# A change to a kernel

A Trainium2 kernel in raw Bass. Each change is traced through the code before it is run; then its result is given, and at the end why.

## The inputs

The reference program's inputs, by name, type and shape:

~~~text
x: float32 [16, 256, 256]
cond_1024: float32 [16, 256]
L0_cond_weight_matrix: float32 [512, 256]
L0_cond_W_proj: float32 [256, 256]
L0_cond_b_proj: float32 [256]
L0_ffn_w_gate: float32 [768, 256]
L0_ffn_w_up: float32 [768, 256]
L0_ffn_w_down: float32 [256, 768]
L1_cond_W_z: float32 [256, 256]
L1_cond_U_z: float32 [256, 256]
L1_cond_C_z: float32 [256, 256]
L1_cond_b_z: float32 [256]
L1_cond_W_r: float32 [256, 256]
L1_cond_U_r: float32 [256, 256]
L1_cond_C_r: float32 [256, 256]
L1_cond_b_r: float32 [256]
L1_cond_W: float32 [256, 256]
L1_cond_U: float32 [256, 256]
L1_cond_C: float32 [256, 256]
L1_cond_b: float32 [256]
L1_ffn_gate_w: float32 [256, 8]
L1_ffn_c_fc: float32 [8, 256, 1024]
L1_ffn_fc_bias: float32 [8, 1, 1024]
L1_ffn_c_proj: float32 [8, 1024, 256]
L1_ffn_proj_bias: float32 [8, 1, 256]
~~~

## The kernel

This version passes the check below. Parts that the changes do not touch are left out, as marked.

~~~python
from contextlib import ExitStack
import numpy as np
import concourse.bass as bass
from concourse import mybir
F32 = mybir.dt.float32
F16 = mybir.dt.float16
I16 = mybir.dt.int16
U16 = mybir.dt.uint16
U32 = mybir.dt.uint32
ALU = mybir.AluOpType
ACT = mybir.ActivationFunctionType
X = mybir.AxisListType.X
P = 128
BATCH, STEPS, D = 16, 256, 256
N = BATCH * STEPS
K = D // P
F = 768
FO = F // P
BLK = 512
NB = N // BLK
# ... lines 21 to 23 left out
E, TOPK = 8, 2
H = 4 * D
HM = H // P
CAP = int(1.25 * N * TOPK / E)
CT = CAP // P
SLOT_TILES = E * CT
QMAX = 32767.0
TINY = 1e-12
SC = 256.0
# ... lines 33 to 36 left out
C_ID, C_BLESS, C_BSAME, C_TLESS, C_IOTA, C_EIDX, C_EOFF, C_TILE, C_P1, C_DUM, C_END = np.cumsum(
# ... lines 38 to 53 left out
class Chain:
    def __init__(self, eng, sem, base=0):
        self.eng, self.sem, self.base, self.n = eng, sem, base, 0
    def link(self, ins):
        ins.then_inc(self.sem, 1)
        self.n += 1
    def wait(self):
        self.eng.wait_ge(self.sem, self.base + self.n)
# ... lines 62 to 64 left out
class Space:
    def __init__(self, nc, ctx, tag):
        self.nc, self.ctx, self.tag = nc, ctx, tag
    def sb(self, name, shape, dt):
        return self.ctx.enter_context(self.nc.sbuf_tensor(f"{self.tag}_{name}", shape, dt))
    def ps(self, name, shape, dt=F32):
        return self.ctx.enter_context(self.nc.psum_tensor(f"{self.tag}_ps_{name}", shape, dt))
    def sem(self, name):
        return self.ctx.enter_context(self.nc.semaphore(f"{self.tag}_{name}"))
def pair_products(wh, wl, xh, xl):
    return ((wh, xh), (wl, xh), (wh, xl))
def stage_logits(nc, a, keep):
    x0h, x0l, wTh, wTl, scal, cst = keep["x0h"], keep["x0l"], keep["wTh"], keep["wTl"], keep["scal"], keep["cst"]
    with ExitStack() as ctx:
# ... lines 79 to 85 left out
        xin = s.sb("xin", [P, 2, K, BLK], F32)
# ... lines 87 to 96 left out
        d_small, d_w = s.sem("d_small"), s.sem("d_w")
        d_x = [s.sem(f"d_x{i}") for i in range(2)]
        u_mm, u_done, v_mm, v_done = s.sem("u_mm"), s.sem("u_done"), s.sem("v_mm"), s.sem("v_done")
        L_mm, L_read, dq, w_deq = s.sem("L_mm"), s.sem("L_read"), s.sem("dq"), s.sem("w_deq")
        w_tr, w_hi, w_lo = s.sem("w_tr"), s.sem("w_hi"), s.sem("w_lo")
        mx_own, mx_all, sc_own, sc_done = s.sem("mx_own"), s.sem("mx_all"), s.sem("sc_own"), s.sem("sc_done")
        q_done, hi_done, lo_done, pad = s.sem("q_done"), s.sem("hi_done"), s.sem("lo_done"), s.sem("pad")
        NG = WCOLS // BLK
        def source(n):
            if n < 2 * K * FO:
                mat, k, o = n // (K * FO), n % (K * FO) // FO, n % FO
# ... lines 108 to 110 left out
        with nc.Block() as block:
            @block.sync
            def _(sp):
                sp.dma_start(cst[:], a["consts"]).then_inc(d_small, 16)
# ... lines 115 to 118 left out
                xT = a["xT"].rearrange("(k p) n -> p k n", p=P)
                with sp.Fori(0, NB // 2) as i:
                    for par in range(2):
                        sp.wait_ge(L_mm, 2 * i + par + 1)
                        sp.dma_start(xin[:, par], xT[:, :, bass.ds((2 * i + par) * BLK, BLK)]).then_inc(d_x[par], 16)
            @block.scalar
            def _(act):
# ... lines 126 to 136 left out
                act.activation(vT[:], ps_set[:, K * BATCH:2 * K * BATCH], ACT.Copy).then_inc(v_done, 1)
                for g in range(NG):
                    act.wait_ge(w_tr, g + 1)
                    act.activation(wTh[:, g * BLK:(g + 1) * BLK], ps_w[g % 2][:], ACT.Copy).then_inc(w_hi, 1)
                with act.Fori(0, NB) as j:
                    act.wait_ge(q_done, j + 1)
                    act.activation(x0h[:, :, bass.ds(j * BLK, BLK)], q[:],
                                   ACT.Copy).then_inc(hi_done, 1)
            @block.tensor
            def _(pe):
# ... lines 147 to 159 left out
                pe.sem_inc(L_mm, 2)
                with pe.Fori(0, NB // 2) as i2:
                    for par in range(2):
                        pe.wait_ge(d_x[par], 16 * i2 + 16)
                        pe.wait_ge(L_read, 2 * i2 + par + 1)
# ... lines 165 to 170 left out
                for g in range(NG):
                    if g >= 2:
                        pe.wait_ge(w_lo, g - 1)
                    for n in range(4):
                        c0 = source(4 * g + n)
                        i = pe.transpose(ps_w[g % 2][:, n * P:(n + 1) * P], wraw[:, c0:c0 + P], cst[:, C_ID:C_ID + P])
                    i.then_inc(w_tr, 1)
            @block.gpsimd
            def _(pool):
                pool.memset(x0h[:, :, N:N + P], 0.0).then_inc(pad, 1)
                pool.memset(x0l[:, :, N:N + P], 0.0).then_inc(pad, 1)
                pool.wait_ge(mx_own, 1)
                pool.partition_all_reduce(allmax[:, 1:2], allmax[:, 0:1], P, bass.bass_isa.ReduceOp.max).then_inc(mx_all, 1)
                pool.wait_ge(pad, 2)
            @block.vector
            def _(dve):
                c = Chain(dve, dq)
                dve.sem_inc(L_read, 2)
# ... lines 189 to 191 left out
                wide = [P, WCOLS // QBLOCK, QBLOCK]
                c.step(dve.tensor_reduce(wscale[:, 0], w3, X, ALU.max, apply_absolute_value=True))
                c.step(dve.tensor_scalar(wscale[:, 1], wscale[:, 0], 1.0 / 7.0, TINY, ALU.mult, ALU.max))
                c.step(dve.reciprocal(wscale[:, 2], wscale[:, 1]))
                c.step(dve.tensor_scalar(wscale[:, 3], wscale[:, 1], SC, None, ALU.mult))
                c.step(dve.tensor_tensor(w3, w3, wscale[:, 2].unsqueeze(2).to_broadcast(wide), ALU.mult))
                c.step(dve.tensor_scalar(wint[:], wraw[:], 7.0, -8.0, ALU.min, ALU.max))
                dve.tensor_tensor(w3, i3, wscale[:, 3].unsqueeze(2).to_broadcast(wide), ALU.mult).then_inc(w_deq, 1)
                dve.wait_ge(v_done, 1)
                with dve.Fori(0, NB // 2) as i2:
                    for par in range(2):
                        j = 2 * i2 + par
                        dve.wait_ge(L_mm, j + 3)
                        for m in range(K):
                            out = L[:, m, bass.ds(j * BLK, BLK)].rearrange("p (t b) -> p t b", b=BATCH)
                            o = dve.tensor_tensor(out, ps_L[par][m][:].rearrange("p (t b) -> p t b", b=BATCH),
                                                  vT[:, m].unsqueeze(1).to_broadcast([P, BLK // BATCH, BATCH]), ALU.add)
                        o.then_inc(L_read, 1)
                        dve.wait_ge(L_read, j + 3)
                        dve.tensor_reduce(blkmax[:, bass.ds(j, 1)], L[:, :, bass.ds(j * BLK, BLK)], mybir.AxisListType.XY, ALU.max,
                                          apply_absolute_value=True).then_inc(sc_own, 1)
                for g in range(NG):
                    dve.wait_ge(w_hi, g + 1)
                    dve.tensor_tensor(wTl[:, g * BLK:(g + 1) * BLK], ps_w[g % 2][:], wTh[:, g * BLK:(g + 1) * BLK],
                                      ALU.subtract).then_inc(w_lo, 1)
                dve.wait_ge(sc_own, NB)
                dve.tensor_reduce(allmax[:, 0:1], blkmax[:], X, ALU.max).then_inc(mx_own, 1)
                dve.wait_ge(mx_all, 1)
                c = Chain(dve, sc_done)
                c.step(dve.tensor_scalar(scal[:, S_X:S_X + 1], allmax[:, 1:2], 1.0 / QMAX, TINY, ALU.mult, ALU.max))
                c.step(dve.reciprocal(scal[:, S_TMP:S_TMP + 1], scal[:, S_X:S_X + 1]))
                dve.sem_inc(lo_done, 1)
                with dve.Fori(0, NB) as j:
                    dve.wait_ge(lo_done, j + 1)
                    dve.tensor_scalar(q[:], L[:, :, bass.ds(j * BLK, BLK)], scal[:, S_TMP:S_TMP + 1], QMAX, ALU.mult,
                                      ALU.min).then_inc(q_done, 1)
                    dve.wait_ge(hi_done, j + 1)
                    dve.tensor_tensor(x0l[:, :, bass.ds(j * BLK, BLK)], q[:], x0h[:, :, bass.ds(j * BLK, BLK)],
                                      ALU.subtract).then_inc(lo_done, 1)
(S_X, S_TMP, S_PU, S_PG, S_UP, S_GATE, S_CUP, S_CGATE, S_G2, S_C2, S_O, S_CO, S_XU, S_ALLU, S_ALLG, S_US2, S_DN, S_R, S_G65,
 S_MXA, S_MXB, S_END) = range(22)
def column(scal, n):
    return scal[:, n:n + 1]
def stage_gate_up(nc, a, keep):
    x0h, x0l, wTh, wTl, scal = keep["x0h"], keep["x0l"], keep["wTh"], keep["wTl"], keep["scal"]
    qup, R = keep["qup"], keep["R"]
    RING = 6
    with ExitStack() as ctx:
        s = Space(nc, ctx, "gu")
        unitmax = s.sb("unitmax", [P, 2, NB, FO], F32)
        rmax = s.sb("rmax", [P, NB * FO], F32)
# ... lines 243 to 273 stand in the diff
                pool.partition_all_reduce(scal[:, S_ALLU:S_ALLG + 1], scal[:, S_PU:S_PG + 1], P,
                                          bass.bass_isa.ReduceOp.max).then_inc(all_max, 1)
                pool.wait_ge(r_all, 1)
                pool.partition_all_reduce(column(scal, S_MXB), column(scal, S_MXA), P,
# ... lines 278 to 309 stand in the diff
                c.step(dve.tensor_scalar(column(scal, S_XU), column(scal, S_X), 1.0 / SC, None, ALU.mult))
                c.step(dve.tensor_scalar(scal[:, S_UP:S_GATE + 1], scal[:, S_ALLU:S_ALLG + 1], column(scal, S_XU), 1.0 / QMAX,
                                         ALU.mult, ALU.mult))
                c.step(dve.tensor_scalar(scal[:, S_UP:S_GATE + 1], scal[:, S_UP:S_GATE + 1], TINY, None, ALU.max))
# ... lines 314 to 330 stand in the diff
                c.step(dve.tensor_scalar(column(scal, S_G2), column(scal, S_MXB), column(scal, S_G65), 1.0 / QMAX, ALU.mult, ALU.mult))
                c.step(dve.tensor_scalar(column(scal, S_G2), column(scal, S_G2), TINY, None, ALU.max))
                c.step(dve.reciprocal(column(scal, S_R), column(scal, S_G2)))
                c.step(dve.tensor_tensor(column(scal, S_C2), column(scal, S_R), column(scal, S_G65), ALU.mult))
                c.step(dve.tensor_tensor(column(scal, S_US2), column(scal, S_G2), column(scal, S_UP), ALU.mult))
def stage_product(nc, a, keep):
    scal, qup, R = keep["scal"], keep["qup"], keep["R"]
    PIECE = 1536
    NP = FO * N // PIECE
    with ExitStack() as ctx:
        s = Space(nc, ctx, "pr")
        q2 = [s.sb(f"q2{i}", [P, PIECE], I16) for i in range(2)]
        pmax = s.sb("pmax", [P, NP], F32)
        q2_done, p_done, pm, all_own, all_max, v_sc = (s.sem(n) for n in ("q2_done", "p_done", "pm", "all_own", "all_max", "v_sc"))
        Rf = R[:].rearrange("p o n -> p (o n)")
        uf = qup[:].rearrange("p o n -> p (o n)")
        with nc.Block() as block:
            @block.scalar
            def _(act):
                with act.Fori(0, NP // 2) as i:
                    for par in range(2):
                        n = 2 * i + par
                        act.wait_ge(p_done, n + 1)
                        act.activation(q2[par][:], Rf[:, bass.ds(n * PIECE, PIECE)], ACT.Copy,
                                       scale=column(scal, S_C2)).then_inc(q2_done, 1)
            @block.gpsimd
            def _(pool):
                pool.wait_ge(all_own, 1)
                pool.partition_all_reduce(column(scal, S_MXB), column(scal, S_MXA), P,
                                          bass.bass_isa.ReduceOp.max).then_inc(all_max, 1)
            @block.vector
            def _(dve):
                dve.sem_inc(p_done, 2)
                with dve.Fori(0, NP // 2) as i:
                    for par in range(2):
                        n = 2 * i + par
                        cols = bass.ds(n * PIECE, PIECE)
                        dve.wait_ge(q2_done, n + 1)
                        dve.tensor_tensor(Rf[:, cols], q2[par][:], uf[:, cols], ALU.mult).then_inc(p_done, 1)
                        dve.wait_ge(p_done, n + 3)
                        dve.tensor_reduce(pmax[:, bass.ds(n, 1)], Rf[:, cols], X, ALU.max, apply_absolute_value=True).then_inc(pm, 1)
                dve.wait_ge(pm, NP)
                dve.tensor_reduce(column(scal, S_MXA), pmax[:], X, ALU.max).then_inc(all_own, 1)
                dve.wait_ge(all_max, 1)
                c = Chain(dve, v_sc)
                c.step(dve.tensor_scalar(column(scal, S_O), column(scal, S_MXB), column(scal, S_US2), 1.0 / QMAX, ALU.mult, ALU.mult))
                c.step(dve.tensor_scalar(column(scal, S_O), column(scal, S_O), TINY, None, ALU.max))
                c.step(dve.reciprocal(column(scal, S_R), column(scal, S_O)))
                c.step(dve.tensor_tensor(column(scal, S_CO), column(scal, S_R), column(scal, S_US2), ALU.mult))
                c.step(dve.tensor_scalar(column(scal, S_DN), column(scal, S_O), 1.0 / SC, None, ALU.mult))
def stage_down(nc, a, keep):
    x1h, x1l, wTh, wTl, scal, R, cst = (keep[n] for n in ("x0h", "x0l", "wTh", "wTl", "scal", "R", "cst"))
    D0 = 2 * K * F
# ... lines 384 to 476 stand in the diff
    table = keep["table"]
    G = 3
    R_, Z_, C_ = range(G)
    NC2 = NT // 2
    with ExitStack() as ctx:
        s = Space(nc, ctx, "gru")
        condT = s.sb("condT", [P, K, BATCH], F32)
        raw = s.sb("raw", [P, 2, G, K, D], F32)
        cond_w = s.sb("cond_w", [P, G, K, D], F32)
        bias = s.sb("bias", [P, G * K], F32)
        gwraw = s.sb("gwraw", [P, K, E], F32)
        wh, wl = s.sb("wh", [P, 2, G, K, D], F16), s.sb("wl", [P, 2, G, K, D], F16)
        gwh, gwl = s.sb("gwh", [P, K, E], F16), s.sb("gwl", [P, K, E], F16)
        idh, idsc = s.sb("idh", [P, P], F16), s.sb("idsc", [P, P], F16)
        vf = s.sb("vf", [P, G * K, BATCH], F32)
        vh, vl = s.sb("vh", [P, G * K, BATCH], F16), s.sb("vl", [P, G * K, BATCH], F16)
        xc = [s.sb(f"xc{p}", [P, 2, K, P], F16) for p in range(2)]
        hh = [s.sb(f"hh{p}", [P, K, P], F16) for p in range(2)]
        hl = [s.sb(f"hl{p}", [P, K, P], F16) for p in range(2)]
        Hf = s.sb("Hf", [P, K, BATCH], F32)
        r, z, th, rv, zc, av, mv = (s.sb(n, [P, K, BATCH], F32) for n in ("r", "z", "th", "rv", "zc", "av", "mv"))
        rhh, rhl = s.sb("rhh", [P, K, BATCH], F16), s.sb("rhl", [P, K, BATCH], F16)
        rows = [s.sb(f"rows{p}", [P, 2 * D], F16) for p in range(2)]
        psg = [[s.ps(f"g{g}{p}", [P, BLK]) for p in range(2)] for g in range(G)]
        ps_t = s.ps("t", [P, 2 * BLK], F16)
        ps_l = s.ps("l", [P, BLK])
        d_in, d_tab, rows_free = s.sem("d_in"), s.sem("d_tab"), s.sem("rows_free")
        v_mm, setup, xc_ready, proj_done = s.sem("v_mm"), s.sem("setup"), s.sem("xc_ready"), s.sem("proj_done")
        r_mm, z_mm, c_mm, r_done, z_done, t_done = (s.sem(n) for n in ("r_mm", "z_mm", "c_mm", "r_done", "z_done", "t_done"))
        rh_hi, rh_lo, h_hi, h_lo, dv = (s.sem(n) for n in ("rh_hi", "rh_lo", "h_hi", "h_lo", "dv"))
        tile_mm, lg_read, row_done, init = s.sem("tile_mm"), s.sem("lg_read"), s.sem("row_done"), s.sem("init")
        def cols(step):
            return slice(step * BATCH, (step + 1) * BATCH)
        with nc.Block() as block:
            @block.sync
            def _(sp):
                sp.dma_start(condT[:], a["condT"].rearrange("(k p) b -> p k b", p=P)).then_inc(d_in, 16)
                sp.dma_start(bias[:], a["b_gru"]).then_inc(d_in, 16)
                sp.dma_start(gwraw[:], a["gate_w"].rearrange("(k p) e -> p k e", p=P)).then_inc(d_in, 16)
                for g in range(G):
                    sp.dma_start(cond_w[:, g], a["C_gru"][g].rearrange("(k p) n -> p k n", p=P)).then_inc(d_in, 16)
                    sp.dma_start(raw[:, 0, g], a["U_gru"][g].rearrange("(k p) n -> p k n", p=P)).then_inc(d_in, 16)
                    sp.dma_start(raw[:, 1, g], a["W_gru"][g].rearrange("(k p) n -> p k n", p=P)).then_inc(d_in, 16)
                sp.sem_inc(rows_free, 2)
                with sp.Fori(0, NC2) as i:
                    for par in range(2):
                        c = 2 * i + par
                        sp.wait_ge(row_done, c + 2)
                        sp.dma_start(table[bass.ds(c * P, P), 0:2 * D], rows[par][:].bitcast(U16)).then_inc(d_tab, 16)
                        sp.wait_ge(d_tab, 16 * c + 16)
                        sp.sem_inc(rows_free, 1)
                sp.wait_ge(row_done, NT + 2)
                sp.dma_start(table[NT * P:(NT + 1) * P, 0:2 * D], rows[0][:].bitcast(U16)).then_inc(d_tab, 16)
                sp.wait_ge(d_tab, 16 * (NT + 1))
            @block.gpsimd
            def _(pool):
                def fetch(c, par):
                    pool.tensor_copy(xc[par][:, 0], x1h[:, :, bass.ds(c * P, P)])
                    pool.tensor_copy(xc[par][:, 1], x1l[:, :, bass.ds(c * P, P)]).then_inc(xc_ready, 1)
                fetch(0, 0)
                with pool.Fori(0, NC2) as i:
# ... lines 538 to 542 left out
            def _(pe):
                def share_of_x(par, lo, hi):
                    n = 0
                    for g in range(G):
                        for m in range(K):
                            out = psg[g][par][:, m * P:(m + 1) * P]
                            ms = slice(m * P, (m + 1) * P)
                            todo = [(w, x) for k in range(K) for w, x in
                                    pair_products(wh[:, 1, g, k, ms], wl[:, 1, g, k, ms], xc[par][:, 0, k], xc[par][:, 1, k])]
                            for v in (vh, vl):
                                todo.append((idsc[:], v[:, g * K + m].unsqueeze(1).to_broadcast([P, TILE_STEPS, BATCH])))
                            for j, (w, x) in enumerate(todo):
                                if lo <= n < hi:
                                    o = out.rearrange("p (t b) -> p t b", b=BATCH) if j >= 3 * K else out
                                    ins = pe.matmul(o, w, x, start=(m == 0 and j == 0), stop=True, skip_group_check=True)
                                n += 1
                    if hi == n:
                        ins.then_inc(proj_done, 1)
                def recurrence(g, par, step, high, low, low_ready):
# ... lines 562 to 569 left out
                    for m in range(K):
                        for k in range(K):
                            ins = pe.matmul(outs[m], wh[:, 0, g, k, m * P:(m + 1) * P], low(k), start=False, stop=True,
                                            skip_group_check=True)
                    return ins
                def finished_tile(par):
# ... lines 576 to 579 left out
                    for k in range(K):
                        for h, w in ((hh, gwh), (hl, gwh), (hh, gwl)):
                            ins = pe.matmul(ps_l[:, 0:E], h[par][:, k], w[:, k], start=(n == 0), stop=(n == 3 * K - 1))
                            n += 1
                    ins.then_inc(tile_mm, 1)
                pe.wait_ge(d_in, 192)
                for g in range(G):
                    for m in range(K):
                        for k in range(K):
                            c0 = (g * K + m) * BATCH
                            ins = pe.matmul(ps_l[:, c0:c0 + BATCH], cond_w[:, g, k, m * P:(m + 1) * P], condT[:, k],
                                            start=(k == 0), stop=(k == K - 1))
                ins.then_inc(v_mm, 1)
                pe.wait_ge(setup, 1)
                pe.sem_inc(proj_done, 1)
# ... lines 595 to 624 left out
            def _(act):
# ... lines 626 to 629 left out
                act.sem_inc(row_done, 1)
                with act.Fori(0, NC2) as i:
                    for par in range(2):
                        c = 2 * i + par
                        for st in range(TILE_STEPS):
                            t = TILE_STEPS * c + st
                            act.wait_ge(r_mm, t + 1)
                            act.activation(r[:], gate(R_, par, st), ACT.Sigmoid, scale=INV2).then_inc(r_done, 1)
                            act.wait_ge(z_mm, t + 1)
                            act.activation(z[:], gate(Z_, par, st), ACT.Sigmoid, scale=INV2).then_inc(z_done, 1)
# ... lines 640 to 647 left out
                            act.activation(th[:], gate(C_, par, st), ACT.Tanh, scale=INV2).then_inc(t_done, 1)
# ... lines 649 to 654 left out
            def _(dve):
# ... lines 656 to 674 left out
                dve.tensor_tensor(vl[:], vf[:], vh[:], ALU.subtract).then_inc(setup, 1)
                dve.sem_inc(h_hi, 1)
                dve.sem_inc(h_lo, 1)
                dve.sem_inc(lg_read, 1)
                def logits(c):
                    dve.wait_ge(tile_mm, c + 1)
                    dve.tensor_scalar(Lg[:, bass.ds(c, 1)], ps_l[:, 0:E].unsqueeze(1), INV2, None, ALU.mult).then_inc(lg_read, 1)
                with dve.Fori(0, NC2) as i:
                    for par in range(2):
                        c = 2 * i + par
                        for st in range(TILE_STEPS):
# ... lines 686 to 690 left out
                            dve.tensor_tensor(rhl[:], rv[:], rhh[:], ALU.subtract).then_inc(rh_lo, 1)
                            dve.wait_ge(z_done, t + 1)
                            dve.tensor_scalar(zc[:], z[:], -1.0, 1.0, ALU.mult, ALU.add).then_inc(dv, 1)
# ... lines 694 to 701 left out
                            dve.tensor_tensor(hh[par][:, :, cols(st)], mv[:], av[:], ALU.add).then_inc(h_hi, 1)
                            dve.tensor_tensor(Hf[:], mv[:], av[:], ALU.add).then_inc(dv, 1)
# ... lines 704 to 708 left out
def stage_route(nc, a, keep):
    cst, Lg, table, gidx, sidx = keep["cst"], keep["Lg"], keep["table"], keep["gidx"], keep["sidx"]
# ... lines 711 to 713 left out
    with ExitStack() as ctx:
# ... lines 715 to 735 left out
        ch, exp_in, exp_done, prob_ready, d_prob = (s.sem(n) for n in ("ch", "exp_in", "exp_done", "prob_ready", "d_prob"))
        count_in, ranked, ones_ready, ones_used = (s.sem(n) for n in ("count_in", "ranked", "ones_ready", "ones_used"))
# ... lines 738 to 740 left out
        with nc.Block() as block:
            @block.sync
            def _(sp):
                sp.wait_ge(prob_ready, 1)
                sp.dma_start(table[P:, 2 * D:].rearrange("(i p) c -> p i c", p=P), prob2[:].bitcast(U16)).then_inc(d_prob, 16)
# ... lines 746 to 751 left out
            def _(pe):
# ... lines 753 to 762 left out
                for b in range(NQ // QB):
                    pe.wait_ge(ones_ready, b + 1)
                    for q in range(QB):
                        ins = pe.matmul(ps_i[:, 0:2 * SLOT_TILES], onelo[b % 2][:, q], val[b % 2][:, q].rearrange("p a n -> p (a n)"),
                                        start=(b == 0 and q == 0), stop=(b == NQ // QB - 1 and q == QB - 1))
                    ins.then_inc(ones_used, 1)
            @block.vector
            def _(dve):
# ... lines 771 to 787 left out
                dve.tensor_tensor(pr[:, 0], best[:, 1], best[:, 0], ALU.subtract).then_inc(exp_in, 1)
# ... lines 789 to 798 left out
                dve.sem_inc(count_in, 1)
# ... lines 800 to 805 left out
                dve.tensor_tensor(prob2[:], prob[:], eq[:], ALU.add).then_inc(prob_ready, 1)
# ... lines 807 to 820 left out
                for b in range(NQ // QB):
# ... lines 822 to 833 left out
                    dve.sem_inc(ones_ready, 1)
# ... lines 835 to 842 left out
def stage_experts(nc, a, keep):
    table, gidx, sidx, cst, out = keep["table"], keep["gidx"], keep["sidx"], keep["cst"], a["out"]
    GROUPS = [(0, 4), (4, 4), (8, CT - 8)]
    RFC, RG, RY = 4, 3, 4
    UNITS = len(GROUPS) * HM
    with ExitStack() as ctx:
# ... lines 849 to 869 left out
        d_b, d_w, d_s = s.sem("d_b"), s.sem("d_w"), s.sem("d_s")
        d_g = [s.sem(f"d_g{p}") for p in range(2)]
        idx_in, w_hi, w_lo, xt_mm, xt_done = (s.sem(n) for n in ("idx_in", "w_hi", "w_lo", "xt_mm", "xt_done"))
        fc_mm, gel_done, g_hi, g_lo, y_mm, y1_done, y_done, idr, stored, fb_in, w_in = (
            s.sem(n) for n in ("fc_mm", "gel_done", "g_hi", "g_lo", "y_mm", "y1_done", "y_done", "idr", "stored", "fb_in", "w_in"))
        def order(T, fc, proj):
            T(0), T(1), fc(0), T(2), fc(1), proj(0), fc(2), proj(1), proj(2)
        with nc.Block() as block:
            @block.sync
            def _(sp):
                sp.dma_start(fcb[:], a["fc_bias"]).then_inc(d_b, 16)
                sp.dma_start(pjb[:], a["proj_bias"].partition_broadcast(P)).then_inc(d_b, 16)
                with sp.Fori(0, E + 1) as e:
                    sp.wait_ge(w_lo, 2 * e + 1)
                    sp.dma_start(wst[0][:], a["c_fc"][bass.ds(e % E, 1)].squeeze(0).rearrange("(k p) n -> p k n", p=P)).then_inc(d_w, 16)
                    sp.dma_start(wst[1][:], a["c_proj"][bass.ds(e % E, 1)].squeeze(0).rearrange("(k p) n -> p k n", p=P)).then_inc(d_w, 16)
            @block.gpsimd
            def _(pool):
                def gathers(e, p):
                    n = e % E * CT
                    pool.tensor_copy(gi[p][:], gidx[:, bass.ds(n, CT)]).then_inc(idx_in, 1)
                    pool.tensor_copy(si[p][:], sidx[:, bass.ds(n, CT)]).then_inc(idx_in, 1)
                    pool.wait_ge(idx_in, 2 * e + 2)
                    pool.tensor_copy(fb[p][:], fcb[:, bass.ds(e % E * HM, HM)]).then_inc(fb_in, 1)
# ... lines 894 to 897 left out
                def scatters(e, p):
                    for t in range(CT):
                        n = e * CT + t
                        pool.wait_ge(y_done, n + 3)
                        pool.sem_inc(stored, 1)
                        pool.indirect_dma_start(out=out, out_offset=bass.IndirectOffsetOnAxis(ap=si[p][:, t:t + 1], axis=0),
                                                in_=y[(p * CT + t) % RY][:], in_offset=None, compute_op=ALU.add).then_inc(d_s, 16)
                        pool.wait_ge(d_s, 16 * n + 16)
                def weights(e, visit, p):
                    pool.wait_ge(d_g[p], 16 * CT * visit)
                    pool.tensor_copy(weight[p][:], got[p][:, :, 2 * D:].bitcast(F32)[:, :, bass.ds(e % E, 1)]).then_inc(w_in, 1)
                pool.wait_ge(d_b, 32)
                pool.sem_inc(stored, RY - 1)
# ... lines 911 to 919 left out
            def _(pe):
                pe.sem_inc(y_mm, CT + 1)
                pe.wait_ge(idr, 1)
                with pe.Fori(0, E // 2) as i:
                    for p in range(2):
                        e = 2 * i + p
                        def T(g):
# ... lines 927 to 929 left out
                            for t in range(t0, t0 + nt):
                                pe.wait_ge(xt_done, CT * e + t + 1)
                                for j in range(2 * K):
                                    ins = pe.transpose(ps_x[t % 2][:, j * P:(j + 1) * P], got[p][:, t, j * P:(j + 1) * P].bitcast(F16), idh[:])
                                ins.then_inc(xt_mm, 1)
                        def fc(g):
# ... lines 936 to 939 left out
                            cols = slice(t0 * P, (t0 + nt) * P)
                            for m in range(HM):
                                u = g * HM + m
                                pe.wait_ge(gel_done, UNITS * e + u + 1)
                                ms, n = slice(m * P, (m + 1) * P), 0
                                for k in range(K):
                                    for w, x in pair_products(wh[p][0][:, k, ms], wl[p][0][:, k, ms], xg[:, 0, k, cols], xg[:, 1, k, cols]):
                                        ins = pe.matmul(ps_f[u % RFC][:, 0:nt * P], w, x, start=(n == 0), stop=(n == 3 * K - 1))
                                        n += 1
                                ins.then_inc(fc_mm, 1)
                        def proj(g):
                            t0, nt = GROUPS[g]
                            gb = (p + g) % 2
                            pe.wait_ge(g_lo, UNITS * e + (g + 1) * HM + RG)
                            for t in range(t0, t0 + nt):
                                pe.wait_ge(y1_done, CT * e + t + 1)
                                cs, n = slice((t - t0) * P, (t - t0 + 1) * P), 0
                                for k in range(HM):
                                    for x, w in ((Gh, wh), (Gl, wh), (Gh, wl)):
                                        ins = pe.matmul(ps_y[t % 2][:, 0:D], x[gb][:, k, cs], w[p][1][:, k], start=(n == 0),
                                                        stop=(n == 3 * HM - 1))
                                        n += 1
                                ins.then_inc(y_mm, 1)
                        order(T, fc, proj)
            @block.scalar
            def _(act):
                def split_high(e, p):
                    act.wait_ge(d_w, 32 * e + 32)
                    act.wait_ge(y_mm, CT * e + 1)
                    for j in range(2):
                        act.activation(wh[p][j][:], wst[j][:], ACT.Copy, scale=SC).then_inc(w_hi, 1)
                act.sem_inc(gel_done, RFC)
                act.sem_inc(y_done, 2)
                act.wait_ge(d_b, 32)
                split_high(0, 0)
                with act.Fori(0, E // 2) as i:
                    for p in range(2):
                        e = 2 * i + p
                        def fc(g):
# ... lines 979 to 981 left out
                            for m in range(HM):
                                u = g * HM + m
                                act.wait_ge(fc_mm, UNITS * e + u + 1)
                                act.wait_ge(g_lo, UNITS * e + u + 1)
# ... lines 986 to 989 left out
                        def proj(g):
# ... lines 991 to 993 left out
                            for t in range(t0, t0 + nt):
                                act.wait_ge(y1_done, CT * e + t + 3)
                                act.wait_ge(stored, CT * e + t + 1)
                                act.activation(y[(p * CT + t) % RY][:], y1[t % 2][:], ACT.Copy,
                                               scale=weight[p][:, t]).then_inc(y_done, 1)
                        order(lambda g: None, fc, proj)
            @block.vector
            def _(dve):
                def split_low(e, p):
                    for j in range(2):
                        dve.wait_ge(w_hi, 2 * e + j + 1)
                        flat = [x[:].rearrange("p a b -> p (a b)") for x in (wl[p][j], wst[j], wh[p][j])]
                        dve.scalar_tensor_tensor(out=flat[0], in0=flat[1], scalar=SC, in1=flat[2], op0=ALU.mult,
                                                 op1=ALU.subtract).then_inc(w_lo, 1)
# ... lines 1008 to 1044 left out
def adaln_ffn_moe_kernel(nc, a, stages=99):
    with ExitStack() as ctx:
        s = s0 = Space(nc, ctx, "all")
        keep = {
            "cst": s.sb("cst", [P, C_END], F32),
            "scal": s.sb("scal", [P, S_END], F32),
            "x0h": s.sb("x0h", [P, K, N + P], F16),
            "x0l": s.sb("x0l", [P, K, N + P], F16),
# ... lines 1053 to 1055 left out
            keep["wTh"] = s.sb("wTh", [P, WCOLS], F16)
            keep["wTl"] = s.sb("wTl", [P, WCOLS], F16)
            stage_logits(nc, a, keep)
            keep["R"] = s.sb("R", [P, FO, N], F32)
            with ExitStack() as inner2:
                keep["qup"] = Space(nc, inner2, "ffn").sb("qup", [P, FO, N], I16)
# ... lines 1062 to 1064 left out
        if stages > 4:
            keep["Lg"] = s0.sb("Lg", [P, NT + 1, E], F32)
            keep["gidx"], keep["sidx"] = (s0.sb(n, [P, SLOT_TILES], U32) for n in ("gidx", "sidx"))
            keep["table"] = nc.dram_tensor("state_rows", (P * (NT + 1), ROW), U16, kind="Internal").ap()
# ... lines 1069 to 1073 left out
def laid_out(v):
    c = np.ascontiguousarray
    cols = lambda b: c(b.reshape(-1, P).T)
# ... lines 1077 to 1109 left out
~~~

## The check

Each version is built for the chip and then run in the instruction-level simulator with its race detector on. The run must end, and the outputs must be finite and agree with the reference within bounds. A version can fail by a data race, a semaphore race, a deadlock, NaN or inf, wrong values, a read of memory that it has not written, or a refusal by the build. The simulator fills memory that was never written with NaN and refuses most reads of bytes that still belong to an earlier tile. The race detector takes semaphore waits and drains, with what follows from them, as order. Queue order serves between TensorE's matmuls and transposes, except in the row-tile case below; on another engine it does not order a compute instruction's write after an earlier compute instruction's read, whatever the distance. It also counts as data races, when nothing orders them, two engines on one PSUM bank and 32-partition quadrant, reads included; two matmuls from different row tiles of one tiling mode into one bank and quadrant; and two Pool instructions in which different Q7 cores both read or both write the same 16 partitions, the cores being counted from each operand's start partition. A wait on an engine's compute instruction covers its earlier compute instructions. Most reads of SBUF or PSUM bytes last written under another tensor's name are refused, padding included.

## Change 1, to the kernel above

~~~diff
--- before.py
+++ after.py
@@ -243,31 +243,35 @@
         gq = [s.sb(f"gq{i}", [P, BLK], I16) for i in range(2)]
         sg = [s.sb(f"sg{i}", [P, BLK], F32) for i in range(2)]
         sq = [s.sb(f"sq{i}", [P, BLK], U16) for i in range(2)]
-        ps = [s.ps(f"ps{i}", [P, BLK]) for i in range(RING)]
-        mm0, rd0, mm1, rd1 = s.sem("mm0"), s.sem("rd0"), s.sem("mm1"), s.sem("rd1")
-        own_max, all_max, v_sc, sc_ready = s.sem("own_max"), s.sem("all_max"), s.sem("v_sc"), s.sem("sc_ready")
-        sig_done, R_done, rm, sq_done = s.sem("sig_done"), s.sem("R_done"), s.sem("rm"), s.sem("sq_done")
-        gq_done, up_done, r_all, init = s.sem("gq_done"), s.sem("up_done"), s.sem("r_all"), s.sem("init")
-        UNITS = 2 * FO
-        def products(pe, mm, rd):
-            with pe.Fori(0, NB) as j:
-                for u in range(UNITS):
-                    pe.wait_ge(rd, UNITS * j + u + 1)
-                    mat, o = divmod(u, FO)
-                    i = 0
-                    for k in range(K):
-                        w0 = (mat * K + k) * F + o * P
-                        cols = bass.ds(j * BLK, BLK)
-                        for w, xx in pair_products(wTh[:, w0:w0 + P], wTl[:, w0:w0 + P], x0h[:, k, cols], x0l[:, k, cols]):
-                            ins = pe.matmul(ps[u % RING][:], w, xx, start=(i == 0), stop=(i == 3 * K - 1))
-                            i += 1
-                    ins.then_inc(mm, 1)
+        ps = [s.ps(f"p{i}", [P, BLK]) for i in range(RING)]
+        mm0, rd_up, rd_gate, mm1, rd1 = s.sem("mm0"), s.sem("rd_up"), s.sem("rd_gate"), s.sem("mm1"), s.sem("rd1")
+        upmax, own_max, all_max = s.sem("upmax"), s.sem("own_max"), s.sem("all_max")
+        v_sc, sc_ready, sig_done, R_done, rm, sq_done, r_all, up_int = (
+            s.sem(n) for n in ("v_sc", "sc_ready", "sig_done", "R_done", "rm", "sq_done", "r_all", "up_int"))
+        def unit(pe, j, mat, o, bank, done):
+            n = 0
+            cols = bass.ds(j * BLK, BLK)
+            for k in range(K):
+                w0 = (mat * K + k) * F + o * P
+                for w, x in pair_products(wTh[:, w0:w0 + P], wTl[:, w0:w0 + P], x0h[:, k, cols], x0l[:, k, cols]):
+                    ins = pe.matmul(ps[bank][:], w, x, start=(n == 0), stop=(n == 3 * K - 1))
+                    n += 1
+            ins.then_inc(done, 1)
         with nc.Block() as block:
             @block.tensor
             def _(pe):
-                products(pe, mm0, rd0)
-                pe.wait_ge(rd0, RING + NB * UNITS)
-                products(pe, mm1, rd1)
+                with pe.Fori(0, NB) as j:
+                    for o in range(FO):
+                        pe.wait_ge(rd_up, FO * j + o + 1)
+                        unit(pe, j, 0, o, 2 * o % RING, mm0)
+                        pe.wait_ge(rd_gate, FO * j + o + 1)
+                        unit(pe, j, 1, o, (2 * o + 1) % RING, mm0)
+                pe.wait_ge(rd_up, NB * FO + RING // 2)
+                pe.wait_ge(rd_gate, NB * FO + RING // 2)
+                with pe.Fori(0, NB) as j:
+                    for o in range(FO):
+                        pe.wait_ge(rd1, FO * j + o + 1)
+                        unit(pe, j, 1, o, o, mm1)
             @block.gpsimd
             def _(pool):
                 pool.wait_ge(own_max, 1)
@@ -278,32 +282,37 @@
                                           bass.bass_isa.ReduceOp.max).then_inc(all_max, 1)
             @block.scalar
             def _(act):
+                act.sem_inc(rd_up, RING // 2)
                 act.sem_inc(rd1, RING)
+                with act.Fori(0, NB) as j:
+                    for o in range(FO):
+                        act.wait_ge(mm0, 2 * (FO * j + o) + 1)
+                        act.activation(R[:, o, bass.ds(j * BLK, BLK)], ps[2 * o % RING][:], ACT.Copy).then_inc(rd_up, 1)
                 act.wait_ge(sc_ready, 1)
                 with act.Fori(0, NB) as j:
-                    for u in range(UNITS):
-                        act.wait_ge(mm1, UNITS * j + u + 1)
-                        mat, o = divmod(u, FO)
-                        if mat == 0:
-                            act.activation(qup[:, o, bass.ds(j * BLK, BLK)], ps[u % RING][:], ACT.Copy,
-                                           scale=column(scal, S_CUP)).then_inc(rd1, 1)
-                        else:
-                            g = u % 2
-                            act.wait_ge(R_done, FO * j + o + 1)
-                            act.activation(gq[g][:], ps[u % RING][:], ACT.Copy, scale=column(scal, S_CGATE)).then_inc(rd1, 1)
-                            act.wait_ge(rd1, UNITS * j + u + RING + 1)
-                            act.activation(sg[g][:], gq[g][:], ACT.Sigmoid, scale=column(scal, S_GATE)).then_inc(sig_done, 1)
+                    cols = bass.ds(j * BLK, BLK)
+                    act.activation(qup[:, 0:FO // 2, cols], R[:, 0:FO // 2, cols], ACT.Copy, scale=column(scal, S_CUP)).then_inc(up_int, 1)
+                    for o in range(FO):
+                        g = o % 2
+                        act.wait_ge(mm1, FO * j + o + 1)
+                        act.wait_ge(R_done, FO * j + o + 1)
+                        act.activation(gq[g][:], ps[o][:], ACT.Copy, scale=column(scal, S_CGATE)).then_inc(rd1, 1)
+                        act.wait_ge(rd1, FO * j + o + RING + 1)
+                        act.activation(sg[g][:], gq[g][:], ACT.Sigmoid, scale=column(scal, S_GATE)).then_inc(sig_done, 1)
             @block.vector
             def _(dve):
-                dve.sem_inc(rd0, RING)
+                dve.sem_inc(rd_gate, RING // 2)
                 dve.sem_inc(R_done, 2)
                 with dve.Fori(0, NB) as j:
-                    for u in range(UNITS):
-                        mat, o = divmod(u, FO)
-                        dve.wait_ge(mm0, UNITS * j + u + 1)
-                        dve.tensor_reduce(unitmax[:, mat, bass.ds(j, 1), o:o + 1], ps[u % RING][:], X, ALU.max,
-                                          apply_absolute_value=True).then_inc(rd0, 1)
-                dve.wait_ge(rd0, RING + NB * UNITS)
+                    for o in range(FO):
+                        dve.wait_ge(rd_up, FO * j + o + 1 + RING // 2)
+                        dve.tensor_reduce(unitmax[:, 0, bass.ds(j, 1), o:o + 1], R[:, o, bass.ds(j * BLK, BLK)], X, ALU.max,
+                                          apply_absolute_value=True).then_inc(upmax, 1)
+                        dve.wait_ge(mm0, 2 * (FO * j + o) + 2)
+                        dve.tensor_reduce(unitmax[:, 1, bass.ds(j, 1), o:o + 1], ps[(2 * o + 1) % RING][:], X, ALU.max,
+                                          apply_absolute_value=True).then_inc(rd_gate, 1)
+                dve.wait_ge(upmax, NB * FO)
+                dve.wait_ge(rd_gate, RING // 2 + NB * FO)
                 dve.tensor_reduce(scal[:, S_PU:S_PG + 1], unitmax[:], mybir.AxisListType.XY, ALU.max).then_inc(own_max, 1)
                 dve.wait_ge(all_max, 1)
                 c = Chain(dve, v_sc)
@@ -314,17 +323,21 @@
                 c.step(dve.reciprocal(scal[:, S_CUP:S_CGATE + 1], scal[:, S_UP:S_GATE + 1]))
                 c.step(dve.tensor_scalar(scal[:, S_CUP:S_CGATE + 1], scal[:, S_CUP:S_CGATE + 1], column(scal, S_XU), None, ALU.mult))
                 dve.tensor_scalar(column(scal, S_G65), column(scal, S_GATE), 1.0 / 65536.0, None, ALU.mult).then_inc(sc_ready, 1)
+                dve.wait_ge(sc_ready, 1)
                 with dve.Fori(0, NB) as j:
+                    cols = bass.ds(j * BLK, BLK)
+                    dve.tensor_scalar(qup[:, FO // 2:FO, cols], R[:, FO // 2:FO, cols], column(scal, S_CUP), QMAX, ALU.mult, ALU.min)
                     for o in range(FO):
                         g = o % 2
                         n = FO * j + o
                         dve.wait_ge(sig_done, n + 1)
                         dve.tensor_scalar(sq[g][:], sg[g][:], 65536.0, 65535.0, ALU.mult, ALU.min).then_inc(sq_done, 1)
+                        if o == 0:
+                            dve.wait_ge(up_int, j + 1)
                         dve.wait_ge(sq_done, n + 1)
-                        dve.tensor_tensor(R[:, o, bass.ds(j * BLK, BLK)], gq[g][:], sq[g][:], ALU.mult).then_inc(R_done, 1)
+                        dve.tensor_tensor(R[:, o, cols], gq[g][:], sq[g][:], ALU.mult).then_inc(R_done, 1)
                         dve.wait_ge(R_done, n + 3)
-                        dve.tensor_reduce(rmax[:, bass.ds(n, 1)], R[:, o, bass.ds(j * BLK, BLK)], X, ALU.max,
-                                          apply_absolute_value=True).then_inc(rm, 1)
+                        dve.tensor_reduce(rmax[:, bass.ds(n, 1)], R[:, o, cols], X, ALU.max, apply_absolute_value=True).then_inc(rm, 1)
                 dve.wait_ge(rm, NB * FO)
                 dve.tensor_reduce(column(scal, S_MXA), rmax[:], X, ALU.max).then_inc(r_all, 1)
                 dve.wait_ge(all_max, 2)
@@ -384,93 +397,120 @@
     with ExitStack() as ctx:
         s = Space(nc, ctx, "dn")
         xin = [s.sb(f"xin{i}", [P, K, BLK], F32) for i in range(2)]
-        qo, qh, ql = s.sb("qo", [P, FO, BLK], I16), s.sb("qh", [P, FO, BLK], F16), s.sb("ql", [P, FO, BLK], F16)
+        qo = s.sb("qo", [P, FO, BLK], I16)
+        qh = [s.sb(f"qh{i}", [P, FO, BLK], F16) for i in range(2)]
+        ql = [s.sb(f"ql{i}", [P, FO, BLK], F16) for i in range(2)]
         x1 = [s.sb(f"x1{i}", [P, K, BLK], F32) for i in range(2)]
         rows = s.sb("rows", [P, 4, D], F32)
-        ps_d = [[s.ps(f"ps_d{p}{m}", [P, BLK]) for m in range(K)] for p in range(2)]
-        ps_t = [s.ps(f"ps_t{i}", [P, 2, D]) for i in range(2)]
+        ps_d = [[s.ps(f"d{p}{m}", [P, BLK]) for m in range(K)] for p in range(2)]
+        ps_t = [s.ps(f"t{i}", [P, 2, D]) for i in range(2)]
         d_x = [s.sem(f"d_x{i}") for i in range(2)]
-        d_out = s.sem("d_out")
+        d_out, stored = s.sem("d_out"), s.sem("stored")
         qo_done, qh_done, ql_done, mm, x1_done, hi_done, lo_done, tr, rows_done = (
             s.sem(n) for n in ("qo_done", "qh_done", "ql_done", "mm", "x1_done", "hi_done", "lo_done", "tr", "rows_done"))
+        def blocks(eng, one):
+            one(0, 0)
+            with eng.Fori(0, (NB - 4) // 2) as i:
+                one(2 * i + 1, 1)
+                one(2 * i + 2, 0)
+            for j in range(NB - 3, NB):
+                one(j, j % 2)
+        def before(j, n):
+            return not isinstance(j, int) or j + n < NB
         with nc.Block() as block:
             @block.sync
             def _(sp):
                 xT = a["xT"].rearrange("(k p) n -> p k n", p=P)
+                sp.sem_inc(stored, 1)
                 sp.dma_start(a["out"][N:N + DUMMY, :], cst[:, 0:D]).then_inc(d_out, 16)
-                with sp.Fori(0, NB // 2) as i:
-                    for par in range(2):
-                        j = 2 * i + par
+                sp.wait_ge(d_out, 16)
+                for par in range(2):
+                    sp.dma_start(xin[par][:], xT[:, :, par * BLK:(par + 1) * BLK]).then_inc(d_x[par], 16)
+                def one(j, par):
+                    sp.wait_ge(rows_done, j + 2)
+                    sp.dma_start(a["out"][bass.ds(j * BLK, BLK), :].rearrange("(c p) n -> p c n", p=P), rows[:]).then_inc(d_out, 16)
+                    if before(j, 2):
                         sp.wait_ge(x1_done, j + 1)
-                        sp.dma_start(xin[par][:], xT[:, :, bass.ds(j * BLK, BLK)]).then_inc(d_x[par], 16)
-                sp.wait_ge(d_out, 16 * (NB + 1))
+                        sp.dma_start(xin[par][:], xT[:, :, bass.ds((j + 2) * BLK, BLK)]).then_inc(d_x[par], 16)
+                    sp.wait_ge(d_out, 16 * j + 32)
+                    sp.sem_inc(stored, 1)
+                blocks(sp, one)
             @block.scalar
             def _(act):
                 def integers(j):
                     act.wait_ge(ql_done, j + 1)
                     act.activation(qo[:], R[:, :, bass.ds(j * BLK, BLK)], ACT.Copy, scale=column(scal, S_CO)).then_inc(qo_done, 1)
+                def rows_out(j):
+                    act.wait_ge(tr, j + 2)
+                    act.wait_ge(stored, j + 1)
+                    for h in range(2):
+                        r = act.activation(rows[:, 2 * h:2 * h + 2], ps_t[h][:], ACT.Copy)
+                    r.then_inc(rows_done, 1)
+                def one(j, par):
+                    if before(j, 2):
+                        integers(j + 2)
+                    act.wait_ge(x1_done, j + 1)
+                    act.activation(x1h[:, :, bass.ds(j * BLK, BLK)], x1[par][:], ACT.Copy, scale=SC).then_inc(hi_done, 1)
+                    if not isinstance(j, int) or j > 0:
+                        rows_out(j - 1)
                 act.sem_inc(rows_done, 1)
-                with act.Fori(0, NB // 2) as i:
-                    for par in range(2):
-                        j = 2 * i + par
-                        integers(j)
-                        act.wait_ge(x1_done, j + 3)
-                        act.activation(x1h[:, :, bass.ds(j * BLK, BLK)], x1[par][:], ACT.Copy, scale=SC).then_inc(hi_done, 1)
-                        act.wait_ge(tr, j + 2)
-                        act.wait_ge(d_out, 16 * j + 16)
-                        for h in range(2):
-                            r = act.activation(rows[:, 2 * h:2 * h + 2], ps_t[h][:], ACT.Copy)
-                        r.then_inc(rows_done, 1)
-                        act.wait_ge(rows_done, j + 2)
-                        act.dma_start(a["out"][bass.ds(j * BLK, BLK), :].rearrange("(c p) n -> p c n", p=P), rows[:])\
-                           .then_inc(d_out, 16)
+                integers(0)
+                integers(1)
+                blocks(act, one)
+                rows_out(NB - 1)
             @block.tensor
             def _(pe):
+                def rows_back(j, par):
+                    pe.wait_ge(x1_done, j + 1)
+                    pe.wait_ge(rows_done, j + 1)
+                    for c in range(4):
+                        for k in range(K):
+                            ins = pe.transpose(ps_t[c // 2][:, c % 2, k * P:(k + 1) * P], x1[par][:, k, c * P:(c + 1) * P],
+                                               cst[:, C_ID:C_ID + P])
+                    ins.then_inc(tr, 1)
+                def one(j, par):
+                    pe.wait_ge(ql_done, j + 2)
+                    for m in range(K):
+                        n = 0
+                        for k in range(FO):
+                            w0 = D0 + k * D + m * P
+                            for w, x in pair_products(wTh[:, w0:w0 + P], wTl[:, w0:w0 + P], qh[par][:, k], ql[par][:, k]):
+                                ins = pe.matmul(ps_d[par][m][:], w, x, start=(n == 0), stop=(n == 3 * FO - 1))
+                                n += 1
+                    ins.then_inc(mm, 1)
+                    if not isinstance(j, int) or j > 0:
+                        rows_back(j - 1, 1 - par)
                 pe.sem_inc(mm, 1)
                 pe.sem_inc(tr, 1)
-                with pe.Fori(0, NB // 2) as i2:
-                    for par in range(2):
-                        j = 2 * i2 + par
-                        pe.wait_ge(ql_done, j + 2)
-                        pe.wait_ge(x1_done, j + 1)
-                        for m in range(K):
-                            i = 0
-                            for k in range(FO):
-                                w0 = D0 + k * D + m * P
-                                for w, xx in pair_products(wTh[:, w0:w0 + P], wTl[:, w0:w0 + P], qh[:, k], ql[:, k]):
-                                    ins = pe.matmul(ps_d[par][m][:], w, xx, start=(i == 0), stop=(i == 3 * FO - 1))
-                                    i += 1
-                        ins.then_inc(mm, 1)
-                        pe.wait_ge(x1_done, j + 3)
-                        pe.wait_ge(rows_done, j + 1)
-                        for c in range(4):
-                            for k in range(K):
-                                ins = pe.transpose(ps_t[c // 2][:, c % 2, k * P:(k + 1) * P], x1[par][:, k, c * P:(c + 1) * P],
-                                                   cst[:, C_ID:C_ID + P])
-                        ins.then_inc(tr, 1)
+                blocks(pe, one)
+                rows_back(NB - 1, (NB - 1) % 2)
             @block.vector
             def _(dve):
-                dve.sem_inc(x1_done, 2)
+                def split(j, par):
+                    dve.wait_ge(qo_done, j + 1)
+                    if not isinstance(j, int) or j > 0:
+                        dve.wait_ge(mm, j)
+                    dve.tensor_copy(qh[par][:], qo[:]).then_inc(qh_done, 1)
+                    dve.wait_ge(qh_done, j + 1)
+                    dve.tensor_tensor(ql[par][:], qo[:], qh[par][:], ALU.subtract).then_inc(ql_done, 1)
+                def one(j, par):
+                    if before(j, 1):
+                        split(j + 1, 1 - par)
+                    dve.wait_ge(mm, j + 2)
+                    dve.wait_ge(d_x[par], 8 * (j - par) + 16)
+                    dve.wait_ge(tr, j if not isinstance(j, int) else max(j, 1))
+                    for m in range(K):
+                        o = dve.scalar_tensor_tensor(out=x1[par][:, m], in0=ps_d[par][m][:], scalar=column(scal, S_DN),
+                                                     in1=xin[par][:, m], op0=ALU.mult, op1=ALU.add)
+                    o.then_inc(x1_done, 1)
+                    dve.wait_ge(x1_done, j + 1)
+                    dve.wait_ge(hi_done, j + 1)
+                    dve.scalar_tensor_tensor(out=x1l[:, :, bass.ds(j * BLK, BLK)], in0=x1[par][:], scalar=SC,
+                                             in1=x1h[:, :, bass.ds(j * BLK, BLK)], op0=ALU.mult, op1=ALU.subtract)\
+                       .then_inc(lo_done, 1)
                 dve.sem_inc(ql_done, 1)
-                with dve.Fori(0, NB // 2) as i:
-                    for par in range(2):
-                        j = 2 * i + par
-                        dve.wait_ge(qo_done, j + 1)
-                        dve.wait_ge(mm, j + 1)
-                        dve.tensor_copy(qh[:], qo[:]).then_inc(qh_done, 1)
-                        dve.wait_ge(qh_done, j + 1)
-                        dve.tensor_tensor(ql[:], qo[:], qh[:], ALU.subtract).then_inc(ql_done, 1)
-                        dve.wait_ge(mm, j + 2)
-                        dve.wait_ge(d_x[par], 16 * i + 16)
-                        dve.wait_ge(tr, j + 1)
-                        for m in range(K):
-                            o = dve.scalar_tensor_tensor(out=x1[par][:, m], in0=ps_d[par][m][:], scalar=column(scal, S_DN),
-                                                         in1=xin[par][:, m], op0=ALU.mult, op1=ALU.add)
-                        o.then_inc(x1_done, 1)
-                        dve.wait_ge(hi_done, j + 1)
-                        dve.scalar_tensor_tensor(out=x1l[:, :, bass.ds(j * BLK, BLK)], in0=x1[par][:], scalar=SC,
-                                                 in1=x1h[:, :, bass.ds(j * BLK, BLK)], op0=ALU.mult, op1=ALU.subtract)\
-                           .then_inc(lo_done, 1)
+                split(0, 0)
+                blocks(dve, one)
                 dve.wait_ge(lo_done, NB)
 def stage_gru(nc, a, keep):
     x1h, x1l, cst, Lg = keep["x0h"], keep["x0l"], keep["cst"], keep["Lg"]
~~~

### Trace

1. Hunks, in order.
- Gate-up setup: PSUM tensors renamed `p{i}` (RING=6, one bank each). `rd0` becomes `rd_up` and `rd_gate`; new `upmax`, `up_int`; `unit` replaces `products`.
- PE: pass one puts up on even banks and gate on odd; pass two does gate only, bank `o`.
- ACT: copies up to `R` in pass one; later quantises half of `qup` from `R`.
- DVE: up maximum from `R`, gate maximum from PSUM; quantises the other half of `qup`; waits `sc_ready` and `up_int`.
- Down setup: `qh`, `ql` doubled; `stored`, `blocks`, `before`.
- Down SP, ACT, PE and DVE: pipeline skewed, stores moved from ACT to SP, `x1_done` loses its initial 2.

2. Gate-up banks, pass one. N=4096, NB=8, FO=6. Up unit n=6j+o uses bank 2o%6: 0,2,4,0,2,4. Is bank 0 free at n=3? PE waits `rd_up` >= 4; ACT starts it at 3, so 4 means unit 0 has been copied. For j=1, o=0 the need is 7, which is unit 3, the previous user of bank 0. Gate goes the same way with `rd_gate` on banks 1,3,5. ACT waits `mm0` >= 2n+1 and DVE >= 2n+2, matching the order up, gate. ACT reads only even banks and DVE only odd ones, so they share none.

3. The turn to pass two. PE waits for both counters at 48+3=51, so every bank has been read. Gate unit n then uses bank o; `rd1` starts at 6 and the wait is n+1, so n=6 needs 7, the read of unit 0. ACT's `mm1` wait is n+1. This holds through n=47.

4. `R` as storage for up. DVE reads `R[:, o, ...]` after `rd_up` >= n+4, which is the copy of unit n. Can ACT later read its own writes unordered? ACT waits `sc_ready`, set by DVE after it had seen `rd_up` 51, so all 48 copies precede the read. DVE has its own `dve.wait_ge(sc_ready, 1)`, which also covers the `S_CUP` write in front of it.

5. Overwriting `R` with the product. For o=0..2 ACT may still be reading the raw values: `if o == 0: dve.wait_ge(up_int, j + 1)` stands before the first write, and it covers o=1 and 2. For o=3..5 the reader is DVE's own `tensor_scalar`, which increments nothing. Is a later DVE write ordered after that read? The `sq` instruction follows it, and `dve.wait_ge(sq_done, n + 1)` precedes the write; a wait on that instruction covers the earlier one. The DVE reductions from pass one are covered by `dve.wait_ge(upmax, NB * FO)`.

6. Small rings in pass two. `gq[g]` and `sg[g]` at n were last read by DVE at n-2. `R_done` starts at 2, so ACT's wait for n+1 means the product n-2 has finished, and the `sq` read came before it. `sq[g]` is rewritten by DVE after its wait of `R_done` >= n+2 in trip n-1, which covers product n-2. `rd1` >= n+7 orders ACT's sigmoid after its `gq` write.

7. Values and `qup`. `R` holds the same fp32 number as PSUM did, and the scale is still `S_CUP`. The halves 0:3 and 3:6 are disjoint and together fill all six blocks. `QMAX` is an upper bound only; the lower side is bounded because the scale comes from the absolute maximum. Pointer scalar plus immediate is legal on VectorE. `stage_product` multiplies `qup`, complete at the block's end.

8. Down loop shape. `blocks` runs 0, then (1,2),(3,4), then 5,6,7, with parities 0,1,0,1,0,1,0,1. The dynamic j reaches 4, so j+2=6 is in range. Int j of 6 or 7 skips `integers(j+2)` and the load; j=7 skips `split(8)`.

9. `qh`/`ql`. `split(j)` writes slot j%2, last read by matmul j-2. `mm` starts at 1, so that matmul makes it j; the wait is `mm` >= j. `qo` for j waits `ql_done` >= j+1, meaning split j-1 has read it (initial 1). PE waits `ql_done` >= j+2, meaning split j is done.

10. `ps_d[par]`. The removed `pe.wait_ge(x1_done, j + 1)` used to protect it. Who orders matmul j after DVE's read for j-2? PE runs `rows_back(j-2)` inside `one(j-1)`, which waits `x1_done` >= j-1, exactly the read of block j-2, before matmul j issues. For j=2, `rows_back(0)` waits 1.

11. `x1[par]` at j has three readers from j-2. PE: `tr` >= j, and `rows_back(j-2)` makes it j from an initial 1. ACT: `hi_done` >= j was waited in trip j-1. DVE's own `x1l` read: `dve.wait_ge(x1_done, j)` in trip j-1 waits on an instruction issued after `x1l` j-2, so it is covered. The new `x1_done` wait also orders the read by `x1l` after the write.

12. `ps_t` and `rows`. `rows_back(j)` waits `rows_done` >= j+1, that is `rows_out(j-1)` with the initial 1. `rows_out(j)` waits `tr` >= j+2 and `stored` >= j+1; SP raises `stored` to j+1 only after `d_out` shows store j-1 landed. SP waits `rows_done` >= j+2 before store j.

13. DMA counts. `xin` loads: `d_x[par]` wait 8*(j-par)+16 gives 16,16,32,32, up to 64 at j=6 and 7. The reload for j+2 follows `x1_done` >= j+1, so the reader is done and the earlier count was met. Stores are taken one at a time; the last wait is 16*7+32=144=9*16, the dummy store included. The Trainium skill says only the full 16 means landed, and each wait here asks for full counts with one transfer in flight per semaphore.

14. Deadlock. Split 0 needs `integers(0)` (`ql_done` 1); `integers(1)` needs split 0; split 1 needs `mm` 1; matmul 0 needs `ql_done` 2; x1(0) needs `mm` 2, `tr` 1, `d_x` 16. ACT `one(0)` first does `integers(2)`, needing split 1, which DVE issued before x1(0). Trip 2: DVE needs xin from SP after store 0, which needs `rows_out(0)` in ACT `one(1)`, which needs `x1_done` 2 and `tr` 2. Both precede x1(2). Middle trip 4: store 2 follows `rows_out(2)` after x1(3). The tail, `rows_back(7)`, `rows_out(7)`, store 7, closes.

15. Space. Is 12 KiB of growth safe? R 98304, x0 33792, weights about 18432, this stage 51200 come to about 201.7 thousand bytes against about 208 KiB, with `qup` gone. The size of `cst` and a few lines are left out, but the remainder is about 11 thousand bytes. PSUM uses six banks.

16. Weighing. No fault was met. The riskiest new access is the in-place rewrite of `R`, closed by `up_int` and `sq_done`; next is `ps_d` reuse, closed by the wait inside `rows_back`. Space rests on unseen constants. The version is expected to pass.

Verdict before the run: it passes the check (chance of passing: 86 in 100).

### Result

The version passed the check.

## Why change 1 passed

A near version deadlocked:

~~~text
DeadlockException: Deadlock detected!
simulate(): machine quiescent with 5 timeline(s) still parked — deadlock:
  Core 0: SP waits for ACT, ACT waits for DVE, DVE waits for SP.
  The program has branches, so an instruction said to be still to come may never run.
  Core 0: SP is stuck at I-1219 (DMACopy, kernel.py:431): dn_rows_done (Sem157) is 1 and must be >= 2. ACT I-1340 (Activation, kernel.py:447) would add 1, but comes 4 instructions after I-6393, where ACT is stuck; 5 more instructions would add to it.
[cut]
~~~

From that version to this one:

~~~diff
--- before.py
+++ after.py
@@ -498,5 +498,5 @@
                         split(j + 1, 1 - par)
                     dve.wait_ge(mm, j + 2)
-                    dve.wait_ge(d_x[par], 16 * (j // 2) + 16 if isinstance(j, int) else 8 * (j + 1 - par) + 8 + 8 * par)
+                    dve.wait_ge(d_x[par], 8 * (j - par) + 16)
                     dve.wait_ge(tr, j if not isinstance(j, int) else max(j, 1))
                     for m in range(K):
~~~

The place most easily broken is the `xin` wait in the skewed down stage, because SP reloads a slot only after DVE has consumed it. The passing line is `dve.wait_ge(d_x[par], 8 * (j - par) + 16)`. It gives 16, 16, 32, 32, up to 64, which is what the loads through block j deliver.

The near version's loop expression reduces to 8j + 16 for either parity. With par 0 that is right (32 at j=2). With par 1, j=1 asks `d_x[1]` for 24, while only the opening load's 16 exists. The next 16 comes from SP's `one(1)`, after `x1_done` reaches 2, which DVE adds only past that wait.

The message fits: SP waits for `dn_rows_done` to be 2, with 1 present. The missing increment is `rows_out(0)` in ACT's `one(1)`, behind `act.wait_ge(x1_done, j + 1)`. The message says ACT waits for DVE and DVE for SP. The part shown prints no value for DVE's wait; the 24 is recounted from the code.

The deciding rule comes from the code's counts and the message: a wait must be met by increments that do not themselves need what the waiter does past that wait. The other orders hold too: `up_int` and `sq_done` guard the rewrite of `R`, and the wait in `rows_back` guards `ps_d`.

On a chip. No chip run of this version is shown, and a pass in the simulator leaves that open.

The trace in hindsight. The forecast was right. Step 13 decided it: it ran the `d_x[par]` wait to 16, 16, 32, 32 and 64, and step 14 carried the SP, ACT and DVE circle through trips 2 and 4. Step 15 rested on left-out lines: the release of `qup`, the sizes of `cst` and the weight width. Its sum recounts to 201728 bytes, leaving about 11,100, and the pass settles that the build found space.

To carry over. When a loop over alternating buffers is peeled and its load moved behind the consumer, evaluate each wait formula at the first trip of each parity. Compare it with the increments that can be issued by then without the waiter going past that wait.
